# A change to a kernel

A Trainium2 kernel in raw Bass. Each change is traced through the code before it is run; then its result is given, and at the end why.

## The inputs

From the reference program:

~~~python
kernel_name = 'mk_seq_postln_d1_jaxref_r4_cb6094'
_drawn_inputs = setup_inputs
def setup_inputs(seed: int=0):
    np.random.seed(seed)
    _w = jnp.asarray
    def _L0_attn_setup():
        import jax, jax.numpy as jnp
        import numpy as np
        B, T, D = (4, 1024, 256)
        def _rmsnorm(y, w):
            return y * jax.lax.rsqrt(jnp.mean(y * y, axis=-1, keepdims=True) + 1e-06) * w
        key = jax.random.key(seed)
        ks = jax.random.split(key, 6)
        std = np.sqrt(2.0 / D).astype(np.float32)
        return {'x': jax.random.normal(ks[0], (B, T, D), dtype=jnp.float32), 'Wr': jax.random.normal(ks[1], (D, D), dtype=jnp.float32) * std, 'Wk': jax.random.normal(ks[2], (D, D), dtype=jnp.float32) * std, 'Wv': jax.random.normal(ks[3], (D, D), dtype=jnp.float32) * std, 'Wo': jax.random.normal(ks[4], (D, D), dtype=jnp.float32) * std, 'decay': jnp.ones((D,), dtype=jnp.float32) * 0.99, 'ln_w': jnp.ones((D,), dtype=jnp.float32)}
    _L0_attn_in = _L0_attn_setup()
    def _L0_ffn_setup():
        import jax, jax.numpy as jnp
        import numpy as np
        def _binarize(w):
            alpha = jax.lax.stop_gradient(jnp.mean(jnp.abs(w), axis=1, keepdims=True))
            bw = alpha * jnp.sign(w)
            return w + jax.lax.stop_gradient(bw - w)
        key = jax.random.key(seed)
        k1, k2, k3, k4, k5 = jax.random.split(key, 5)
        D, H = (256, 1024)
        x = jax.random.normal(k1, (64, 196, D), dtype=jnp.float32)
        w1 = jax.random.normal(k2, (H, D), dtype=jnp.float32) * 0.02
        b1 = jax.random.normal(k3, (H,), dtype=jnp.float32) * 0.02
        w2 = jax.random.normal(k4, (D, H), dtype=jnp.float32) * 0.02
        b2 = jax.random.normal(k5, (D,), dtype=jnp.float32) * 0.02
        return {'x': x, 'w1': w1, 'b1': b1, 'w2': w2, 'b2': b2}
    _L0_ffn_in = _L0_ffn_setup()
    _d = {'L0_attn_x': _L0_attn_in['x'], 'L0_attn_Wr': _L0_attn_in['Wr'], 'L0_attn_Wk': _L0_attn_in['Wk'], 'L0_attn_Wv': _L0_attn_in['Wv'], 'L0_attn_Wo': _L0_attn_in['Wo'], 'L0_attn_decay': _L0_attn_in['decay'], 'L0_attn_ln_w': _L0_attn_in['ln_w'], 'L0_ffn_w1': _L0_ffn_in['w1'], 'L0_ffn_b1': _L0_ffn_in['b1'], 'L0_ffn_w2': _L0_ffn_in['w2'], 'L0_ffn_b2': _L0_ffn_in['b2']}
    _x0 = _d['L0_attn_x']
    _d['L0_attn_x'] = jax.random.normal(jax.random.fold_in(jax.random.key(seed), 1), (8, 2048, 256), dtype=_x0.dtype)
    del _x0
    return _d
def setup_inputs(seed=0):
    import zlib
    import numpy as np
    out = dict(_drawn_inputs(seed))
    spreads = {'L0_attn_decay': (0.9900000095367432, 0.2), 'L0_attn_ln_w': (1.0, 0.2)}
    factors = {'L0_ffn_b1': 8.0, 'L0_ffn_b2': 2.923}
    for name, (base, spread) in spreads.items():
        noise = np.random.default_rng([zlib.crc32(name.encode()), seed]).standard_normal(out[name].shape)
        drawn = base * np.exp(spread * noise) if base else spread * noise
        out[name] = jnp.asarray(drawn.astype(out[name].dtype))
    for name, factor in factors.items():
        out[name] = (out[name] * factor).astype(out[name].dtype)
    return out
~~~

## The kernel

This version passes the check below. Parts that the changes do not touch are left out, as marked.

~~~python
import concourse.bass as bass
from concourse import mybir
from contextlib import ExitStack
P = 128
def postln_layer_kernel(nc, x, Wr, Wk, Wv, Wo, decay, ln_w, w1, b1, w2, b2, out):
    fp32, fp16, bf16 = mybir.dt.float32, mybir.dt.float16, mybir.dt.bfloat16
    ALU, ACT, AX = mybir.AluOpType, mybir.ActivationFunctionType, mybir.AxisListType
    B, T, D = x.shape
    H = w1.shape[0]
    CH = 512
    CPB = T // CH
    NCH = B * CPB
    TT = CH // P
    DC = D // P
    HC = H // P
# ... lines 16 to 21 left out
    EPS_RMS, EPS_LN = 1e-6, 1e-5
    CLIP_SCALE, LOG_CLIP = 1e-10, 23.025850929940457
    CLIP_DEC = 1e-7
# ... lines 25 to 27 left out
    with ctx:
        def sb(name, shape, dt=fp32):
            return ctx.enter_context(nc.sbuf_tensor(name, shape, dt))
        def sem(name):
            return ctx.enter_context(nc.semaphore(name))
        ident = sb("ident", [P, P])
        ones_col = sb("ones_col", [P, 1])
# ... lines 35 to 37 left out
        proj_hi = sb("proj_hi", [P, 3, DC, D], fp16)
        proj_lo = sb("proj_lo", [P, 3, DC, D], fp16)
        wo_hi = sb("wo_hi", [P, DC, D], fp16)
        wo_lo = sb("wo_lo", [P, DC, D], fp16)
# ... lines 42 to 45 left out
        b2_row = sb("b2_row", [P, TT, D])
        alpha2_row = sb("alpha2_row", [P, TT // 2, D])
        diag = sb("diag", [P, DC, P])
        fold = sb("fold", [P, TT, P // TT])
# ... lines 50 to 52 left out
        x_sq = sb("x_sq", [P, TT, D], bf16)
        hid_scale = sb("hid_scale", [P, 1])
        decay_f = sb("decay_f", [P, DC, CH])
        clip_g = sb("clip_g", [P, DC, T])
        w_inv = sb("w_inv", [P, 3])
        proj_in = sb("proj_in", [P, 3, DC, D])
        wo_in = sb("wo_in", [P, DC, D])
        w1_in = sb("w1_in", [P, HC, D])
        w2_in = sb("w2_in", [P, DC, H])
        w1_sgn = sb("w1_sgn", [P, HC, D], fp16)
        w2_sgn = sb("w2_sgn", [P, DC, H], fp16)
        steps = sb("steps", [P, T])
        rows = sb("rows", [2 * DC + HC, P])
        rows_c = sb("rows_c", [P, 2 * DC + HC])
        lnw_c = rows_c[:, DC:2 * DC]
        b1c = rows_c[:, 2 * DC:2 * DC + HC]
        dec_c = sb("dec_c", [P, 2, DC])
# ... lines 70 to 76 left out
        x_in = [sb(f"x_in{n}", [P, TT, D]) for n in range(CPB)]
        x_scl = sb("x_scl", [P, CPB, 5])
        x_root = sb("x_root", [P, 1])
        x_st = sb("x_st", [P, 2, TT, D], fp16)
        x_t = sb("x_t", [P, 2, TT, DC, P], fp16)
        x_hi, x_lo = x_t[:, 0], x_t[:, 1]
        r_tanh = sb("r_tanh", [P, DC, CH])
        k_sb = sb("k_sb", [P, DC, CH])
        kvg = sb("kvg", [P, DC, CH])
        state = [sb(f"state{n}", [P, DC, CH]) for n in range(2)]
        y = sb("y", [P, DC, CH])
        y_hi = sb("y_hi", [P, DC, CH], fp16)
        y_lo = sb("y_lo", [P, DC, CH], fp16)
# ... lines 90 to 94 left out
        y_sq = sb("y_sq", [P, DC, CH])
        y_sqs = sb("y_sqs", [P, CH])
        ms = sb("ms", [P, TT])
        root = sb("root", [P, TT])
        rms = sb("rms", [P, TT])
        u = sb("u", [P, TT, D])
# ... lines 101 to 106 left out
        res = [sb(f"res{n}", [P, TT, D]) for n in range(CPB)]
        x1_st = sb("x1_st", [P, 2, TT, D], fp16)
        x1_t = sb("x1_t", [P, 2, TT, DC, P], fp16)
        x1_hi, x1_lo = x1_t[:, 0], x1_t[:, 1]
        hid = sb("hid", [P, HC, CH])
        hid_hi = sb("hid_hi", [P, HC, CH], fp16)
        hid_lo = sb("hid_lo", [P, HC, CH], fp16)
# ... lines 114 to 123 left out
        z_t = w1_in[:, 0:TT, :]
        y_second = x1_st[:, :, :, :].rearrange("p s tt d -> p (s tt d)").bitcast(fp32).rearrange(
            "p (c t) -> p c t", c=DC)
        ps_o = ctx.enter_context(nc.psum_tensor("ps_o", [P, 2, CH], fp32))
        ps_f = ctx.enter_context(nc.psum_tensor("ps_f", [P, 2, CH], fp32))
        ps_r = ctx.enter_context(nc.psum_tensor("ps_r", [P, 3, CH], fp32))
        ps_s = ctx.enter_context(nc.psum_tensor("ps_s", [P, CH], fp32))
        f1_bank = [ps_f[:, 0, :], ps_f[:, 1, :], ps_r[:, 2, :]]
        NF = len(f1_bank)
        proj_bank = [ps_o[:, 0, :], ps_o[:, 1, :], ps_f[:, 0, :]]
        o_tok = ps_o[:, :, :].rearrange("p a (b d) -> p (a b) d", d=D)
        z_bank = [t[:, n, 0:D] for t in (ps_o, ps_r) for n in range(2)]
        o_last = ps_r[:, 0:2, :].rearrange("p a (b d) -> p (a b) d", d=D)
        x_bank, x_split = [ps_r[:, 1:3, :], ps_o, ps_f], [(x_hi, x_lo), (x1_hi, x1_lo), (x_hi, x_lo)]
        ps_sums = ps_s[:, 0:TT * TT]
# ... lines 139 to 141 left out
        ps_rows = ps_s[:, P // 2:P // 2 + 2 * DC + HC]
        ps_womax = ps_f[:, 0, 0:2]
        ps_arow = ps_s[:, CH - D:CH]
        w_max_16 = w_max[:, :].bitcast(bf16)[:, 1::2]
        s_proj_in = [sem(f"proj_in_s{n}") for n in range(3)]
        s_wo_in, s_w1_in, s_w2_in = (sem(n) for n in ("wo_in_s", "w1_in_s", "w2_in_s"))
        s_rows_in, s_rows_t, s_rows, s_b2_in = (sem(n) for n in ("rows_in_s", "rows_t_s", "rows_s", "b2_in_s"))
        s_zeroed, s_ident, s_const = sem("zeroed_s"), sem("ident_s"), sem("const_s")
        s_wmax, s_wsum = sem("wmax_s"), sem("wsum_s")
        s_setup_pe, s_setup_ev, s_setup_v, s_setup_a = (sem(n) for n in ("setup_pe", "setup_ev", "setup_v", "setup_a"))
# ... lines 152 to 158 stand in the diff
        s_xscl, s_xun = sem("xscl_s"), sem("xun_s")
        s_xtmp = sem("xtmp_s")
        s_tx, s_xh, s_xl, s_xt = sem("tx_s"), sem("xh_s"), sem("xl_s"), sem("xt_s")
        s_proj, s_r, s_kg, s_kvg = sem("proj_s"), sem("r_s"), sem("kg_s"), sem("kvg_s")
        s_scan, s_y, s_ysq, s_ysqs = sem("scan_s"), sem("y_s"), sem("ysq_s"), sem("ysqs_s")
        s_yq, s_yq2, s_yscl, s_yinv2, s_yh, s_yl = (sem(n) for n in (
            "yq_s", "yq2_s", "yscl_s", "yinv2_s", "yh_s", "yl_s"))
        s_bounds, s_xbounds = sem("bounds_s"), sem("xbounds_s")
        s_sums, s_root = sem("sums_s"), sem("root_s")
        s_fold, s_ypart, s_msall = sem("fold_s"), sem("ypart_s"), sem("msall_s")
        s_o, s_ms, s_rms, s_u = sem("o_s"), sem("ms_s"), sem("rms_s"), sem("u_s")
        s_ust, s_umv, s_uve, s_urstd = sem("ust_s"), sem("umv_s"), sem("uve_s"), sem("urstd_s")
        s_x1, s_t1, s_x1h, s_x1l, s_x1t = sem("x1_s"), sem("t1_s"), sem("x1h_s"), sem("x1l_s"), sem("x1t_s")
        s_hh_odd = sem("hh_odd_s")
        s_issued = sem("issued_s")
        s_f1, s_gelu, s_hh, s_hl = sem("f1_s"), sem("gelu_s"), sem("hh_s"), sem("hl_s")
        s_f2, s_zmul, s_x1b, s_zadd = sem("f2_s"), sem("zmul_s"), sem("x1b_s"), sem("zadd_s")
        s_diag, s_arow = sem("diag_s"), sem("arow_s")
        s_hidden, s_hread, s_row = sem("hidden_s"), sem("hidden_read_s"), sem("alpha2_row_s")
        s_xsq, s_xroot = sem("xsq_s"), sem("xroot_s")
        s_zst, s_zmv, s_zve, s_zrstd, s_zout = sem("zst_s"), sem("zmv_s"), sem("zve_s"), sem("zrstd_s"), sem("zout_s")
        s_zlast = sem("zlast_s")
        s_uneg, s_ushift = sem("uneg_s"), sem("ushift_s")
        s_zneg, s_zshift = sem("zneg_s"), sem("zshift_s")
        s_stored = [sem(f"stored_s{n}") for n in range(CPB)]
# ... lines 184 to 194 left out
        def banks(t):
            return t.rearrange("p a (b d) -> p (a b) d", d=D)
        def tile_groups(left):
            n = HC // 2 if left > 2 else 1
            return [slice(h, h + n) for h in range(0, HC, n)]
        POOL_TILES = [[2, 3], [1, 3, 5, 6]]
        ACT_TILES = [[h for h in range(HC) if h not in tiles] for tiles in POOL_TILES]
        pairs = [slice(h, h + 2) for h in range(0, HC, 2)]
        block = ctx.enter_context(nc.Block())
        @block.sync
# ... lines 205 to 210 stand in the diff
            load(1, 0, 1)
            sp.dma_start(wo_in[:, :, :], Wo.rearrange("(c p) d -> p c d", p=P)).then_inc(s_wo_in, 16)
            sp.dma_start(w1_in[:, :, :], w1.rearrange("(c p) d -> p c d", p=P)).then_inc(s_w1_in, 16)
            sp.dma_start(w2_in[:, :, :], w2.rearrange("(c p) h -> p c h", p=P)).then_inc(s_w2_in, 16)
            load(2, 0, 2)
            for n in range(CPB):
                sp.sem_inc(s_stored[n], 16)
            sp.sem_inc(s_zout, TT)
            sp.sem_inc(s_xt, 16)
            sp.sem_inc(s_x1t, 16)
            sp.sem_inc(s_zadd, 1)
            sp.dma_start(b2_row[:, :, :], b2.rearrange("(o n d) -> o n d", o=1, n=1).to_broadcast(
                [P, TT, D])).then_inc(s_b2_in, 16)
            load(3, 0, 3)
            sp.wait_ge(s_sgn, 1)
            sp.dma_start(w1T[:, :, :, :].rearrange("p hc dc t -> p (hc dc) t"),
                         w1_sgn[:, :, :].rearrange("p hc d -> p (hc d)"), transpose=True).then_inc(s_w1T, 16)
            sp.wait_ge(s_sgn2, 1)
            sp.dma_start(w2T[:, :, :, :].rearrange("p dc hc t -> p (dc hc) t"),
                         w2_sgn[:, :, :].rearrange("p dc h -> p (dc h)"), transpose=True).then_inc(s_w2T, 16)
            def transpose(dst, src):
                return sp.dma_start(dst[:, :, :, :, :].rearrange("p s tt dc t -> p (s tt dc) t"),
                                    src[:, :, :, :].rearrange("p s tt d -> p (s tt d)"), transpose=True)
            def step(i, b, j, left):
                if left > 4:
                    sp.wait_ge(s_u, TT * i + TT)
                    load(i + 4, b + 1, j)
                if left > 2:
                    sp.wait_ge(s_x1l, i + 2)
                    sp.wait_ge(s_f1, HC * i + HC)
                    sp.sem_inc(s_issued, 1)
                    transpose(x1_t, x1_st).then_inc(s_x1t, 16)
                if left > 3:
                    sp.wait_ge(s_xl, i + 4)
                    sp.wait_ge(s_proj, 6 * i + 18)
                    sp.sem_inc(s_issued, 1)
                    transpose(x_t, x_st).then_inc(s_xt, 16)
                if left == 1:
                    for part in (slice(0, 2), slice(2, 3), slice(3, TT)):
                        if part.stop <= TT // 2:
                            sp.wait_ge(s_zout, TT * i + TT + part.stop)
                        else:
                            sp.wait_ge(s_zlast, part.stop - TT // 2)
                        sp.dma_start(out_v[i][:, part], res[j][:, part, :]).then_inc(s_stored[j], 16)
            steps_of(sp, lambda: None, step)
            for n in range(CPB):
                sp.wait_ge(s_stored[n], 16 + 16 * B + (32 if n == CPB - 1 else 0))
        @block.tensor
        def _(pe):
            def transposes(dst, src, c, tts=range(TT)):
                for tt in tts:
                    for dc in range(DC):
                        last = nc.tensor.transpose(banks(dst)[:, tt, dc * P:(dc + 1) * P],
                                                   src[:, tt, dc * P:(dc + 1) * P], ident[:, :])
                return last
# ... lines 266 to 271 left out
            def R(c, first, looped=True, ecs=range(DC), slot=0, ms=range(3)):
# ... lines 273 to 277 left out
                for ec in ecs:
                    for m in ms:
# ... lines 280 to 292 left out
                        for w, xx in ((proj_hi, x_split[slot][0]), (proj_hi, x_split[slot][1]),
                                      (proj_lo, x_split[slot][0])):
                            if first and not ec and not m and n == DC:
                                pe.wait_ge(s_xl, c + 1)
                            if first and not ec and n == 2 * DC:
                                pe.wait_ge(s_setup_ev, m + 1)
                            for dc in range(DC):
                                last = nc.tensor.matmul(ps_r[:, m, :], w[:, m, dc, ec * P:(ec + 1) * P],
                                                        xx[:, :, dc, :], start=(n == 0), stop=(n == 3 * DC - 1))
# ... lines 302 to 316 stand in the diff
                elif k == 1:
                    pe.wait_ge(s_u, TT)
                def high(tt):
                    for dc in range(DC):
                        for n, w in enumerate((wo_hi, wo_lo)):
                            nc.tensor.matmul(dst[:, tt, :], y_hi[:, dc, tt * P:(tt + 1) * P], w[:, dc, :],
                                             start=(dc == 0 and n == 0), stop=False)
                def low(tt):
                    for dc in range(DC):
                        last = nc.tensor.matmul(dst[:, tt, :], y_lo[:, dc, tt * P:(tt + 1) * P], wo_hi[:, dc, :],
                                                start=False, stop=(dc == DC - 1))
                    return last
# ... lines 329 to 337 left out
            def T1(c, j, first):
                if not first:
                    pe.wait_ge(s_gelu, HC * c)
                for tt in range(TT):
                    pe.wait_ge(s_x1, TT * c + tt + 1)
                    last = transposes(ps_f[:, :, :], res[j], c, (tt,))
                last.then_inc(s_t1, 1)
            def F1(c, left, tiles=range(HC), moved=False, gates=2, sums_of=None):
# ... lines 346 to 349 left out
                for hc in tiles:
# ... lines 351 to 356 left out
                    if sums_of is not None:
                        pe.wait_ge(s_yq, sums_of + 1)
                        if left > 3:
                            pe.wait_ge(s_xtmp, sums_of + 3)
                    for dc in range(DC):
                        for n, xx in enumerate((x1_hi, x1_lo)):
                            last = nc.tensor.matmul(f1_bank[hc % NF], w1T[:, hc, dc, :],
                                                    xx[:, :, dc, :], start=(dc == 0 and n == 0),
                                                    stop=(dc == DC - 1 and n == 1))
                            if dc == DC - 1 and n == 1:
                                last.then_inc(s_f1, 1)
                            if sums_of is not None and dc == DC - 1 and n == 0:
                                sum_rows(sums_of)
# ... lines 370 to 376 left out
            def sum_bounds(c, left):
                pe.wait_ge(s_ysq, 2 * c + 2)
# ... lines 379 to 382 left out
                if left > 3:
                    pe.wait_ge(s_xtmp, c + 2)
# ... lines 385 to 390 left out
            def F2(c, left, pieces):
# ... lines 392 to 396 left out
                for tiles, hcs in pieces:
                    for hc in hcs:
                        if tiles[0] == 0:
                            pe.wait_ge(s_hl, HC * c + hc + 1)
                        for tt in tiles:
                            for n, hh in enumerate((hid_hi, hid_lo)):
                                last = nc.tensor.matmul(o_tok[:, tt, :], hh[:, hc, tt * P:(tt + 1) * P],
                                                        w2T[:, :, hc, :], start=(hc == 0 and n == 0),
                                                        stop=(hc == HC - 1 and n == 1))
                    if tiles[-1] % 2:
                        last.then_inc(s_f2, 1)
            def F2_last(c):
                pe.wait_ge(s_zmul, 2 * c)
                def products(tt, hcs):
                    for hc in hcs:
                        pe.wait_ge(s_hl, HC * c + hc + 1)
                        for n, hh in enumerate((hid_hi, hid_lo)):
                            last = nc.tensor.matmul(z_bank[tt], hh[:, hc, tt * P:(tt + 1) * P], w2T[:, :, hc, :],
                                                    start=(hc == 0 and n == 0), stop=(hc == HC - 1 and n == 1))
                        if hc == HC - 1:
                            last.then_inc(s_f2, 1)
# ... lines 418 to 428 left out
            def alpha2_to_row():
                pe.wait_ge(s_diag, 1)
                for dc in range(DC):
                    last = nc.tensor.matmul(ps_arow[:, dc * P:(dc + 1) * P], ones_sq[:, :], diag[:, dc, :],
                                            start=True, stop=True)
                last.then_inc(s_arow, 1)
            def proj_transposes(n):
                pe.wait_ge(s_proj_in[n], 16)
                for dc in range(DC):
                    for ec in range(DC):
                        last = nc.tensor.transpose(proj_bank[n][:, dc * D + ec * P:dc * D + (ec + 1) * P],
                                                   proj_in[:, n, ec, dc * P:(dc + 1) * P], ident[:, :])
                last.then_inc(s_setup_pe, 1)
            def wo_transposes():
                pe.wait_ge(s_wo_in, 16)
                for dc in range(DC):
                    for ec in range(DC):
                        last = nc.tensor.transpose(ps_f[:, 1, dc * D + ec * P:dc * D + (ec + 1) * P],
                                                   wo_in[:, ec, dc * P:(dc + 1) * P], ident[:, :])
                last.then_inc(s_setup_pe, 1)
            def prologue():
                n = 2 * DC + HC
                pe.wait_ge(s_ident, 1)
                pe.wait_ge(s_rows_in, 48)
                nc.tensor.transpose(ps_rows, rows[:, :], ident[0:n, 0:n]).then_inc(s_rows_t, 1)
# ... lines 454 to 458 left out
                pe.wait_ge(s_xtmp, 1)
# ... lines 460 to 465 left out
                R(0, True, looped=False, ecs=(0,), ms=(0,))
                pe.wait_ge(s_wscl, 2)
                sum_wmax(ps_wmax[:, 2:3], 2, 1, 3)
                R(0, True, looped=False, ecs=(0,), ms=(1,))
                R(0, True, looped=False, ecs=(0,), ms=(2,))
                pe.wait_ge(s_wscl, 3)
                sum_xbound(1)
                wo_transposes()
                TX(1, 0, 1, True, slot=1)
                sum_wmax(ps_womax, 3, 2, 5)
                R(0, True, looped=False, ecs=(1,))
                R(1, False, looped=False, ecs=(0,), slot=1)
# ... lines 478 to 483 stand in the diff
                idle_products(ps_f[:, 1, :], 6)
                R(2, False, looped=False, ecs=(1,), slot=2, ms=range(2))
                T1(0, 0, True)
                R(2, False, looped=False, ecs=(1,), slot=2, ms=(2,))
                pe.wait_ge(s_ms, 1)
                sum_wmax(ps_wmax[:, 5:6], 5, 1, 6)
                sum_bounds(1, NCH)
# ... lines 491 to 495 left out
                pe.wait_ge(s_ms, 2)
                idle_products(ps_s, 8)
                pe.wait_ge(s_xtmp, 4)
                alpha2_to_row()
                pe.wait_ge(s_w2T, 16)
            def step(i, b, j, left):
# ... lines 502 to 512 left out
                if left > 2:
                    pe.wait_ge(s_ms, i + 2)
# ... lines 515 to 527 left out
        def _(act):
# ... lines 529 to 533 left out
            def r_gates(c, j, ecs=range(DC)):
                act.wait_ge(s_xun, c + 1)
                for ec in ecs:
                    act.wait_ge(s_proj, 6 * c + 3 * ec + 3)
                    nc.scalar.activation(r_tanh[:, ec, :], ps_r[:, 2, :], ACT.Tanh,
                                         scale=x_scl[:, j, 4:5]).then_inc(s_r, 1)
            def ysq(c, ecs=range(DC), y=y):
                for ec in ecs:
                    act.wait_ge(s_y, 2 * c + ec + 1)
                    nc.scalar.activation(y_sq[:, ec, :], y[:, ec, :], ACT.Square,
                                         accum_out=bounds[:, ec:ec + 1]).then_inc(s_ysq, 1)
# ... lines 545 to 583 left out
                act.dma_start(out_v[c], res[j][:, :, :]).then_inc(s_stored[j], 16)
            def norm2(c, j, last=False):
                act.wait_ge(s_zshift, c + 1)
                for tt in range(TT // 2 if last else TT):
                    nc.scalar.activation(res[j][:, tt, :], res[j][:, tt, :], ACT.Identity,
                                         bias=z_shift[:, tt:tt + 1], scale=z_rstd[:, tt:tt + 1]).then_inc(s_zout, 1)
            def hh(c, part):
# ... lines 591 to 599 stand in the diff
            nc.scalar.activation(dec_c[:, 1, :], dec_c[:, 0, :], ACT.Ln).then_inc(s_setup_a, 1)
            act.wait_ge(s_const, 1)
            nc.scalar.activation(warm[:, :], ones_col[:, :], ACT.Exp)
            def proj_split_hi(n):
                act.wait_ge(s_setup_pe, n + 1)
                act.wait_ge(s_wscl, n + 1)
# ... lines 606 to 612 stand in the diff
            def wo_split_hi():
                act.wait_ge(s_setup_pe, 4)
                act.wait_ge(s_lnw, 1)
                for dc in range(DC):
                    nc.scalar.activation(wo_hi[:, dc, :], ps_f[:, 1, dc * D:(dc + 1) * D], ACT.Copy,
                                         scale=lnw_scl[:, dc:dc + 1]).then_inc(s_wo_hi, 1)
            def signs(src, dst, landed, done_s):
                act.wait_ge(landed, 16)
                nc.scalar.activation(dst[:, :, :], src[:, :, :], ACT.Sign).then_inc(done_s, 1)
            def alphas1():
                act.wait_ge(s_w1_in, 16)
                for hc in range(HC):
                    nc.scalar.activation(w1_in[:, hc, :], w1_in[:, hc, :], ACT.Abs,
# ... lines 626 to 635 left out
            def prologue():
                xh(0, 0)
                proj_split_hi(0)
                clip_table(0)
                proj_split_hi(1)
                clip_table(1)
                proj_split_hi(2)
                xsq(1, 0, 1)
# ... lines 644 to 650 stand in the diff
                ysq(0, (0,))
                ysq(0, (1,))
                r_gates(1, 1, (0,))
# ... lines 654 to 663 stand in the diff
                r_gates(2, 2, (0,))
                act.wait_ge(s_sgn2, 1)
                alphas2()
                x1h(0, 1)
                ysq(1, (1,), y=y_second)
                r_gates(2, 2, (1,))
                act.wait_ge(s_ready, 1)
# ... lines 671 to 684 left out
            def second_part(i, b, j, left):
                hh(i, tile_groups(left)[1])
                r_gates(i + 2, (j + 2) % CPB, (0,))
                norm1(i + 1, b + (j + 1) // CPB, (j + 1) % CPB)
                x1h_rows(i + 1, (j + 1) % CPB)
                r_gates(i + 2, (j + 2) % CPB, (1,))
                if left > 3:
                    xh_rows(i + 3, (j + 3) % CPB)
            def step(i, b, j, left):
# ... lines 694 to 706 left out
                elif left > 1:
# ... lines 708 to 711 left out
                    for part in tile_groups(left - 1):
                        if part.start > 3 or left == 2:
                            gelu(i + 1, range(part.start, part.stop))
                        if part.start in ACT_TILES[left == 2]:
                            hh(i + 1, part)
# ... lines 717 to 725 left out
        def _(dve):
# ... lines 727 to 731 left out
            def take_xbound(c, j):
                dve.wait_ge(s_xbounds, c + 1)
                nc.vector.tensor_scalar(x_scl[:, j, 1:2], ps_bounds[:, DC:DC + 1], TINY, 1.0 / TOP ** 2, ALU.max,
                                        ALU.mult).then_inc(s_xtmp, 1)
            def take_bounds(c, xj=None):
                dve.wait_ge(s_bounds, c + 1)
                nc.vector.tensor_reduce(y_q[:, 0:1], ps_bounds[:, 0:DC], AX.X, ALU.add).then_inc(s_yq, 1)
                if xj is not None:
                    nc.vector.tensor_scalar(x_scl[:, xj, 1:2], ps_bounds[:, DC:DC + 1], TINY, 1.0 / TOP ** 2, ALU.max,
                                            ALU.mult).then_inc(s_xtmp, 1)
                dve.wait_ge(s_yq, c + 1)
                nc.vector.tensor_scalar(y_q[:, 1:2], y_q[:, 0:1], 1.0 / YTOP ** 2, TINY, ALU.mult,
                                        ALU.max).then_inc(s_yq2, 1)
            def kvs(c, j, ec, between=None):
                dve.wait_ge(s_xun, c + 1)
                dve.wait_ge(s_proj, 6 * c + 3 * ec + 1)
                nc.vector.scalar_tensor_tensor(out=k_sb[:, ec, :], in0=ps_r[:, 0, :], scalar=x_scl[:, j, 2:3],
                                               in1=clip_g[:, ec, j * CH:(j + 1) * CH], op0=ALU.mult,
# ... lines 750 to 757 left out
            def scans(c, j, ec, y=y):
                dve.wait_ge(s_kvg, DC * c + ec + 1)
                dve.wait_ge(s_r, DC * c + ec + 1)
                first = state[(j + 1) % 2][:, ec, CH - 1:CH] if j % CPB else 0.0
                nc.vector.tensor_tensor_scan(state[j % 2][:, ec, :], decay_f[:, ec, :], kvg[:, ec, :], first,
                                             ALU.mult, ALU.add).then_inc(s_scan, 1)
                dve.wait_ge(s_scan, 2 * c + ec + 1)
                nc.vector.scalar_tensor_tensor(out=y[:, ec, :], in0=r_tanh[:, ec, :], scalar=1.0,
                                               in1=state[j % 2][:, ec, :], op0=ALU.add,
                                               op1=ALU.mult).then_inc(s_y, 1)
            def yl(c, y=y):
                dve.wait_ge(s_yh, c + 1)
                nc.vector.scalar_tensor_tensor(out=y_lo[:, :, :], in0=y[:, :, :], scalar=y_scl[:, :],
# ... lines 771 to 777 stand in the diff
            def mean_sq(c):
                dve.wait_ge(s_sums, c + 1)
# ... lines 780 to 787 stand in the diff
                    dve.wait_ge(s_x1, TT * c)
                for tt in range(TT):
                    if tt % 2 == 0:
                        dve.wait_ge(s_o, 2 * c + tt // 2 + 1)
                    nc.vector.scalar_tensor_tensor(out=u[:, tt, :], in0=src[:, tt, :], scalar=rms[:, tt:tt + 1],
                                                   in1=x_in[j][:, tt, :], op0=ALU.mult,
                                                   op1=ALU.add).then_inc(s_u, 1)
# ... lines 795 to 821 left out
            def hl(c, part, tail=None, first=False):
                if first:
                    dve.wait_ge(s_hh, part.stop)
                elif tail is None:
                    dve.wait_ge(s_hh, HC * c + (HC // 2 if part.stop <= HC // 2 else HC))
                elif part.start in POOL_TILES[tail]:
                    dve.wait_ge(s_hh_odd,  len(POOL_TILES[0]) * tail + POOL_TILES[tail].index(part.start) + 1)
                else:
                    dve.wait_ge(s_hh, HC * (NCH - 2) + len(ACT_TILES[0]) * tail +
                                ACT_TILES[tail].index(part.start) + 1)
                nc.vector.scalar_tensor_tensor(out=hid_lo[:, part, :], in0=hid[:, part, :], scalar=hid_scale[:, :],
                                               in1=hid_hi[:, part, :], op0=ALU.mult,
                                               op1=ALU.subtract).then_inc(s_hl, part.stop - part.start)
# ... lines 835 to 839 left out
            def zadd(c, j):
                dve.wait_ge(s_zmul, 2 * c + 2)
                dve.wait_ge(s_x1b, 16 * c + 16)
                nc.vector.tensor_tensor(res[j][:, :, :], z_t[:, :, :], res[j][:, :, :], ALU.add).then_inc(s_zadd, 1)
            def z_last(c, j):
                dve.wait_ge(s_x1b, 16 * c + 16)
                dve.wait_ge(s_zneg, c)
                for tts in ((0, 1), (2,), (3,)):
# ... lines 848 to 851 left out
                    for tt in tts:
                        dve.wait_ge(s_zmul, 2 * c + tt + 1)
                        nc.vector.tensor_tensor(res[j][:, tt, :], z_t[:, tt, :], res[j][:, tt, :],
                                                ALU.add).then_inc(s_zadd, 1)
# ... lines 856 to 878 left out
            chain = sem("dve_setup_chain")
# ... lines 880 to 888 left out
            def proj_scale(n):
                dve.wait_ge(s_wsum, n + 1)
                link(nc.vector.tensor_scalar(w_inv[:, n:n + 1], ps_wmax[:, n:n + 1], TINY, 1.0 / TOP, ALU.max, ALU.mult))
                nc.vector.reciprocal(w_scl[:, n:n + 1], w_inv[:, n:n + 1]).then_inc(s_wscl, 1)
            def proj_split_lo(n):
                dve.wait_ge(s_proj_hi, n + 1)
                nc.vector.scalar_tensor_tensor(out=proj_lo[:, n].rearrange("p c e -> p (c e)"), in0=proj_bank[n],
# ... lines 896 to 901 stand in the diff
            dve.wait_ge(s_fold, 1)
            nc.vector.tensor_scalar(quarter[:, :, :], quarters[:, :].rearrange("p (o q) -> p o q", o=1).to_broadcast(
                [P, TT, TT]), 1.0 / D, None, ALU.mult)
            nc.vector.tensor_reduce(fold[:, 0, :], ident[:, :].rearrange("p (q t) -> p t q", q=TT), AX.X,
                                    ALU.add).then_inc(s_fold, 1)
            def clip_logs(n):
                dve.wait_ge(s_const, 1)
                dve.wait_ge(s_setup_a, 2)
                part = slice(n * CH, (n + 1) * CH)
# ... lines 911 to 920 stand in the diff
                                           accum_out=bounds[:, DC:DC + 1]).then_inc(s_xsq, 1)
            proj_maximum(0)
            take_xbound(0, 0)
            clip_logs(0)
            proj_scale(0)
            proj_maximum(1)
            xl(0, 0)
            proj_scale(1)
            proj_split_lo(0)
            proj_maximum(2)
            clip_logs(1)
            proj_split_lo(1)
# ... lines 933 to 940 stand in the diff
                nc.vector.tensor_reduce(w_max[:, 3:4], wo_in[:, :, :], AX.XY, ALU.max,
# ... lines 942 to 947 stand in the diff
                link(nc.vector.tensor_scalar(w_max[:, 3:4], w_max[:, 3:4], w_max[:, 4:5], 1.0 / TOP, ALU.mult,
                                             ALU.mult))
                nc.vector.tensor_copy(wo_inv[:, :], w_max[:, 3:4])
                link(nc.vector.reciprocal(w_scl[:, 3:4], w_max[:, 3:4]))
                nc.vector.tensor_scalar(lnw_scl[:, :], lnw_c[:, :], w_scl[:, 3:4], None, ALU.mult).then_inc(s_lnw, 1)
            def wo_split_lo():
                dve.wait_ge(s_wo_hi, DC)
                for dc in range(DC):
                    last = nc.vector.scalar_tensor_tensor(out=wo_lo[:, dc, :], in0=ps_f[:, 1, dc * D:(dc + 1) * D],
                                                          scalar=lnw_scl[:, dc:dc + 1], in1=wo_hi[:, dc, :],
                                                          op0=ALU.mult, op1=ALU.subtract)
                last.then_inc(s_setup_v, 1)
            def hidden_bound():
                dve.wait_ge(s_alpha, HC)
                dve.wait_ge(s_rows, 1)
                link(nc.vector.scalar_tensor_tensor(out=hid_bound[:, 0, :], in0=b1c[:, :], scalar=-1.0,
                                                    in1=b1c[:, :], op0=ALU.mult, op1=ALU.max))
                link(nc.vector.tensor_tensor(hid_bound[:, 1, :], hid_bound[:, 0, :], alpha1[:, :], ALU.add))
                nc.vector.tensor_reduce(w_max[:, 5:6], hid_bound[:, 1, :], AX.X, ALU.max).then_inc(s_wmax, 1)
                nc.vector.tensor_scalar_mul(f1_scale[:, :], alpha1[:, :], 1.0 / (D * X1S)).then_inc(s_ready, 1)
# ... lines 968 to 970 left out
                dve.wait_ge(s_hread, 1)
                link(nc.vector.reciprocal(w_scl[:, 5:6], w_max[:, 5:6]))
                nc.vector.tensor_scalar_mul(hid_scale[:, :], w_scl[:, 5:6], HTOP).then_inc(s_ready, 1)
                dve.wait_ge(s_alpha, HC + DC)
                nc.vector.tensor_scalar(alpha2[:, :], alpha2[:, :], w_max[:, 5:6], 1.0 / (H * HTOP), ALU.mult,
                                        ALU.mult).then_inc(s_hidden, 1)
            def prologue():
# ... lines 978 to 984 stand in the diff
                wo_scale()
# ... lines 986 to 999 stand in the diff
                dve.wait_ge(s_exp, 3 * DC)
                kvs(2, 2, 0)
                norm1(0, 0, 0)
                scans(1, 1, 1, y_second)
                hidden_bound()
                x1l(0)
# ... lines 1006 to 1014 stand in the diff
                kvs(2, 2, 1)
                norm1(1, 0, 1)
                hl(0, pairs[1], first=True)
                hl(0, pairs[2], first=True)
                x1l_rows(1, 1)
                hl(0, pairs[3], first=True)
                scans(2, 2, 1)
                dve.wait_ge(s_row, TT // 2)
            def first_part(i, b, j, left):
                parts = tile_groups(left)
                if left == 2:
                    for part in parts[:2]:
                        hl(i, part, 0)
                residual1(i + 1, (j + 1) % CPB, o_tok if left > 2 else o_last)
                if left > 2:
                    ustats(i + 1)
                    kvs(i + 2, (j + 2) % CPB, 0, between=lambda: hl(i, pairs[0]))
                    for part in pairs[1:]:
                        hl(i, part)
# ... lines 1034 to 1037 left out
                else:
                    ustats(i + 1)
                    for part in parts[2:]:
                        hl(i, part, 0)
                    zstats(i - 1, (j - 1) % CPB)
                    x1l(i + 1)
            def step(i, b, j, left):
# ... lines 1045 to 1052 left out
                if left > 2:
                    block_sums(i + 2)
                if left > 1:
                    zadd(i, j)
                if left > 2:
                    yl(i + 2)
                    mean_sq(i + 2)
# ... lines 1060 to 1066 left out
                if left == 2:
                    for part in tile_groups(left - 1):
                        hl(i + 1, part, 1)
            steps_of(dve, prologue, step)
        @block.gpsimd
        def _(pool):
            def scales(c, j):
                pool.wait_ge(s_xtmp, c + 1)
                nc.gpsimd.tensor_tensor(x_scl[:, j, 0:1], x_scl[:, j, 1:2], neg_half[:, 0:1], ALU.pow).then_inc(s_xscl, 1)
            def unscales(c, j):
# ... lines 1077 to 1079 left out
                nc.gpsimd.tensor_tensor(x_scl[:, j, 2:5], w_inv[:, :],
                                        x_root[:, :].to_broadcast([P, 3]), ALU.mult).then_inc(s_xun, 1)
            def x1b(c, j):
# ... lines 1083 to 1085 left out
                pool.dma_start(res[j][:, :, :], b2_row[:, :, :], accum_op=ALU.add).then_inc(s_x1b, 16)
            def y_scale(c):
                pool.wait_ge(s_yq2, c + 1)
                nc.gpsimd.tensor_tensor(y_roots[:, :], y_q[:, 1:2].to_broadcast([P, 2]), halves[:, :],
# ... lines 1090 to 1093 left out
            def ysqs(c):
                pool.wait_ge(s_ysq, 2 * c + 2)
                nc.gpsimd.tensor_tensor(y_sqs[:, :], y_sq[:, 0, :], y_sq[:, 1, :], ALU.add).then_inc(s_ysqs, 1)
            def diagonal():
                pool.wait_ge(s_hidden, 1)
                for dc in range(DC):
                    last = nc.gpsimd.tensor_scalar(diag[:, dc, :], ident[:, :], alpha2[:, dc:dc + 1], 1.0, ALU.mult,
                                                   ALU.mult)
                last.then_inc(s_diag, 1)
            def root_rms(c):
                pool.wait_ge(s_ms, c + 1)
                nc.gpsimd.tensor_tensor(root[:, :], ms[:, :], neg_half[:, :], ALU.pow).then_inc(s_root, 1)
                pool.wait_ge(s_root, c + 1)
                pool.wait_ge(s_yinv2, c + 1)
                nc.gpsimd.tensor_tensor(rms[:, :], root[:, :], y_inv[:, :].to_broadcast([P, TT]),
                                        ALU.mult).then_inc(s_rms, 1)
            def root_u(c, shifted=False):
                pool.wait_ge(s_umv, TT * c + TT)
                stand_alone(pool)
                nc.gpsimd.tensor_scalar(u_ve[:, :], u_mv[:, :, 1], EPS_LN, 1.0, ALU.add, ALU.mult).then_inc(s_uve, 1)
# ... lines 1114 to 1120 left out
            def hh_odd(c, part):
                pool.wait_ge(s_gelu, HC * c + part.stop)
                nc.gpsimd.tensor_scalar(hid_hi[:, part, :], hid[:, part, :], hid_scale[:, :], 1.0, ALU.mult,
                                        ALU.mult).then_inc(s_hh_odd, 1)
            def root_z(c):
# ... lines 1126 to 1128 left out
                nc.gpsimd.tensor_scalar(z_ve[:, :], z_mv[:, :, 1], EPS_LN, 1.0, ALU.add, ALU.mult).then_inc(s_zve, 1)
# ... lines 1130 to 1135 left out
            def root_z_half(c, half):
                cols = slice(2 * half, 2 * half + 2)
# ... lines 1138 to 1140 left out
                nc.gpsimd.tensor_scalar(z_ve[:, cols], z_mv[:, cols, 1], EPS_LN, 1.0, ALU.add,
# ... lines 1142 to 1152 left out
            nc.gpsimd.memset(ones_col[:, :], 1.0)
# ... lines 1154 to 1156 left out
            nc.gpsimd.memset(neg_one[:, :], -1.0)
            nc.gpsimd.memset(halves[:, 0:1], -0.5)
            nc.gpsimd.memset(halves[:, 1:2], 0.5)
            pool.wait_ge(s_zeroed, 1)
            nc.gpsimd.affine_select(out=ident[:, :], in_=ident[:, :], compare_op=ALU.not_equal, fill=1.0, base=0,
                                    pattern=[[-1, P]], channel_multiplier=1).then_inc(s_ident, 1)
            nc.gpsimd.memset(log_clip[:, :], LOG_CLIP)
# ... lines 1164 to 1189 stand in the diff
                diagonal()
                root_rms(1)
                unscales(3, 3)
                pool.wait_ge(s_b2_in, 16)
                x1b(0, 0)
                root_u(1, True)
            def step(i, b, j, left):
                if left == 2:
                    x1b(i + 1, (j + 1) % CPB)
                if left > 2:
                    ysqs(i + 2)
# ... lines 1201 to 1204 left out
                if left in (2, 3):
                    for h in POOL_TILES[left == 2]:
                        hh_odd(i + 1, slice(h, h + 1))
# ... lines 1208 to 1243 left out
~~~

## The check

Each version is built for the chip and then run in the instruction-level simulator with its race detector on. The run must end, and the outputs must be finite and agree with the reference within bounds. A version can fail by a data race, a semaphore race, a deadlock, NaN or inf, wrong values, a read of memory that it has not written, or a refusal by the build. The simulator fills memory that was never written with NaN and refuses most reads of bytes that still belong to an earlier tile.

## Change 1, to the kernel above

~~~diff
--- before.py
+++ after.py
@@ -152,7 +152,7 @@
         s_sgn, s_sgn2, s_ready = sem("sgn_s"), sem("sgn2_s"), sem("weights_ready_s")
         s_w1T, s_w2T = sem("w1T_s"), sem("w2T_s")
         s_winv, s_wscl, s_proj_hi, s_alpha = sem("winv_s"), sem("wscl_s"), sem("proj_hi_s"), sem("alpha_s")
-        s_clip, s_exp = sem("clip_s"), sem("exp_s")
+        s_clip, s_exp, s_clip_late = sem("clip_s"), sem("exp_s"), sem("clip_late_s")
         s_lnw, s_wo_hi = sem("lnw_s"), sem("wo_hi_s")
         s_passed = [sem("passed_pool_s"), sem("passed_dve_s")]
         s_x_in = [sem(f"x_in_s{n}") for n in range(CPB)]
@@ -205,6 +205,9 @@
         def _(sp):
             def load(c, b, j):
                 sp.dma_start(x_in[j][:, :, :], x_v[c]).then_inc(s_x_in[j], 16)
+            for row, w in ((0, decay), (DC, ln_w), (2 * DC, b1)):
+                n = HC if row == 2 * DC else DC
+                sp.dma_start(rows[row:row + n, :], w.rearrange("(c p) -> c p", p=P)).then_inc(s_rows_in, 16)
             load(0, 0, 0)
             for n, w in enumerate((Wk, Wv, Wr)):
                 sp.dma_start(proj_in[:, n], w.rearrange("(c p) d -> p c d", p=P)).then_inc(s_proj_in[n], 16)
@@ -302,15 +305,23 @@
                                 n += 1
                         last.then_inc(s_proj, 1)
             def sum_rows(c):
-                pe.wait_ge(s_ypart, c + 1)
+                pe.wait_ge(s_ypart, c - 1)
                 nc.tensor.matmul(ps_sums, fold[:, :, :].rearrange("p q t -> p (q t)"),
                                  y_part[:, :, :].rearrange("p tt q -> p (tt q)"), start=True,
                                  stop=True).then_inc(s_sums, 1)
+            def sum_squares(c):
+                pe.wait_ge(s_yq, c + 1)
+                pe.wait_ge(s_ysq, 2 * c + 2)
+                for tt in range(TT):
+                    for dc in range(DC):
+                        last = nc.tensor.matmul(ps_sums[:, tt:tt + 1], y_sq[:, dc, tt * P:(tt + 1) * P],
+                                                ones_col[:, :], start=(dc == 0), stop=(dc == DC - 1))
+                last.then_inc(s_sums, 1)
             def O(c, k, last_chunk=False):
                 dst = o_last if last_chunk else o_tok
                 pe.wait_ge(s_yq, c + 1)
-                if k < 2:
-                    sum_rows(c)
+                if k == 1:
+                    sum_squares(c)
                 pe.wait_ge(s_yh, c + 1)
                 if k >= 2 and not last_chunk:
                     pe.wait_ge(s_zmul, 2 * c - 2)
@@ -478,6 +489,7 @@
                 sum_bounds(0, NCH)
                 pe.wait_ge(s_setup_v, 2)
                 TX(2, 0, 2, True, slot=2)
+                sum_squares(0)
                 R(1, False, looped=False, ecs=(1,), slot=1)
                 O(0, 0)
                 R(2, False, looped=False, ecs=(0,), slot=2)
@@ -591,9 +603,6 @@
                 act.wait_ge(s_gelu, HC * c + part.stop)
                 nc.scalar.activation(hid_hi[:, part, :], hid[:, part, :], ACT.Copy,
                                      scale=hid_scale[:, :]).then_inc(s_hh, part.stop - part.start)
-            for row, w in ((0, decay), (DC, ln_w), (2 * DC, b1)):
-                n = HC if row == 2 * DC else DC
-                act.dma_start(rows[row:row + n, :], w.rearrange("(c p) -> c p", p=P)).then_inc(s_rows_in, 16)
             act.wait_ge(s_rows, 1)
             nc.scalar.activation(dec_c[:, 0, :], rows_c[:, 0:DC], ACT.Sigmoid).then_inc(s_setup_a, 1)
             act.wait_ge(s_setup_v, 1)
@@ -606,7 +615,10 @@
                 nc.scalar.activation(proj_hi[:, n].rearrange("p c e -> p (c e)"), proj_bank[n], ACT.Copy,
                                      scale=w_scl[:, n:n + 1]).then_inc(s_proj_hi, 1)
             def clip_table(n):
-                act.wait_ge(s_clip, DC * n + DC)
+                if n < 2:
+                    act.wait_ge(s_clip, DC * n + DC)
+                else:
+                    act.wait_ge(s_clip_late, DC * n - DC)
                 for dc in range(DC):
                     part = clip_g[:, dc, n * CH:(n + 1) * CH]
                     nc.scalar.activation(part, part, ACT.Exp, bias=log_clip[:, :]).then_inc(s_exp, 1)
@@ -644,7 +656,6 @@
                 r_gates(0, 0, (0,))
                 clip_table(2)
                 xh(1, 1, slot=1)
-                signs(w1_in, w1_sgn, s_w1_in, s_sgn)
                 xsq(2, 0, 2)
                 r_gates(0, 0, (1,))
                 wo_split_hi()
@@ -654,10 +665,11 @@
                 yh(0)
                 xh(2, 2, slot=2)
                 clip_table(3)
+                signs(w1_in, w1_sgn, s_w1_in, s_sgn)
                 nc.scalar.activation(warm[:, :], ones_col[:, :], ACT.Gelu)
                 r_gates(1, 1, (1,))
                 signs(w2_in, w2_sgn, s_w2_in, s_sgn2)
-                act.wait_ge(s_ysqs, 1)
+                act.wait_ge(s_sums, 1)
                 ysq(1, (0,), y=y_second)
                 xsq(3, 0, 3, looped=True)
                 alphas1()
@@ -771,7 +783,7 @@
                                                in1=y_hi[:, :, :], op0=ALU.mult,
                                                op1=ALU.subtract).then_inc(s_yl, 1)
             def block_sums(c):
-                dve.wait_ge(s_ysqs, c + 1)
+                dve.wait_ge(s_ysqs, c - 1)
                 nc.vector.tensor_reduce(y_part[:, :, :].rearrange("p tt q -> p (tt q)"),
                                         y_sqs[:, :].rearrange("p (b t) -> p b t", t=P // TT), AX.X, ALU.add,
                                         apply_transpose=True).then_inc(s_ypart, 1)
@@ -780,8 +792,12 @@
                 nc.vector.scalar_tensor_tensor(out=ms_all[:, :, :], in0=ps_sums.rearrange("p (tt q) -> p tt q", q=TT),
                                                scalar=4.0 * EPS_RMS * D, in1=quarter[:, :, :], op0=ALU.add,
                                                op1=ALU.mult).then_inc(s_msall, 1)
-                dve.wait_ge(s_msall, c + 1)
+                dve.wait_ge(s_msall, c - 1)
                 nc.vector.tensor_reduce(ms[:, :], ms_all[:, :, :], AX.X, ALU.add).then_inc(s_ms, 1)
+            def mean_first(c):
+                dve.wait_ge(s_sums, c + 1)
+                nc.vector.tensor_scalar(ms[:, :], ps_sums[:, 0:TT], 1.0 / D, 4.0 * EPS_RMS, ALU.mult,
+                                        ALU.add).then_inc(s_ms, 1)
             def residual1(c, j, src=o_tok, first=False):
                 dve.wait_ge(s_rms, c + 1)
                 if not first:
@@ -896,6 +912,10 @@
                                                scalar=w_scl[:, n:n + 1],
                                                in1=proj_hi[:, n].rearrange("p c e -> p (c e)"), op0=ALU.mult,
                                                op1=ALU.subtract).then_inc(s_setup_ev, 1)
+            dve.wait_ge(s_rows_t, 1)
+            nc.vector.tensor_copy(rows_c[:, :], ps_rows).then_inc(s_rows, 1)
+            dve.wait_ge(s_setup_a, 1)
+            nc.vector.tensor_scalar_max(dec_c[:, 0, :], dec_c[:, 0, :], CLIP_DEC).then_inc(s_setup_v, 1)
             dve.wait_ge(s_ident, 1)
             nc.vector.tensor_reduce(quarters[:, :], ident[:, :].rearrange("p (q t) -> p q t", q=TT), AX.X,
                                     ALU.add).then_inc(s_fold, 1)
@@ -911,10 +931,6 @@
                 for dc in range(DC):
                     nc.vector.tensor_scalar(clip_g[:, dc, part], steps[:, part], dec_c[:, 1, dc:dc + 1], -LOG_CLIP,
                                             ALU.mult, ALU.min).then_inc(s_clip, 1)
-            dve.wait_ge(s_rows_t, 1)
-            nc.vector.tensor_copy(rows_c[:, :], ps_rows).then_inc(s_rows, 1)
-            dve.wait_ge(s_setup_a, 1)
-            nc.vector.tensor_scalar_max(dec_c[:, 0, :], dec_c[:, 0, :], CLIP_DEC).then_inc(s_setup_v, 1)
             dve.wait_ge(s_x_in[0], 16)
             nc.vector.scalar_tensor_tensor(out=x_sq[:, :, :], in0=x_in[0][:, :, :], scalar=1.0, in1=x_in[0][:, :, :],
                                            op0=ALU.mult, op1=ALU.mult,
@@ -933,8 +949,6 @@
             proj_scale(2)
             dve.wait_ge(s_wscl, 3)
             nc.vector.tensor_scalar_mul(w_inv[:, 2:3], w_inv[:, 2:3], 0.5).then_inc(s_winv, 1)
-            clip_logs(2)
-            proj_split_lo(2)
             def wo_maxima():
                 dve.wait_ge(s_wo_in, 16)
                 dve.wait_ge(s_rows, 1)
@@ -942,6 +956,8 @@
                                         apply_absolute_value=True).then_inc(s_wmax, 1)
                 nc.vector.tensor_reduce(w_max[:, 4:5], lnw_c[:, :], AX.X, ALU.max,
                                         apply_absolute_value=True).then_inc(s_wmax, 1)
+            wo_maxima()
+            proj_split_lo(2)
             def wo_scale():
                 dve.wait_ge(s_wsum, 4)
                 link(nc.vector.tensor_scalar_max(w_max[:, 3:5], ps_womax, TINY_ROOT))
@@ -978,7 +994,6 @@
                 dve.wait_ge(s_exp, DC)
                 kvs(0, 0, 0)
                 take_xbound(1, 1)
-                wo_maxima()
                 scans(0, 0, 0)
                 xl(1, 1, slot=1)
                 kvs(0, 0, 1)
@@ -986,14 +1001,12 @@
                 scans(0, 0, 1)
                 wo_split_lo()
                 take_bounds(0, 2)
-                clip_logs(3)
                 dve.wait_ge(s_exp, 2 * DC)
                 kvs(1, 1, 0)
                 scans(1, 1, 0, y_second)
-                block_sums(0)
+                mean_first(0)
                 yl(0)
                 xl(2, 2, slot=2)
-                mean_sq(0)
                 kvs(1, 1, 1)
                 residual1(0, 0, first=True)
                 ustats(0)
@@ -1006,9 +1019,8 @@
                 take_bounds(1, 3)
                 hidden_scale()
                 scans(2, 2, 0)
-                block_sums(1)
                 yl(1, y_second)
-                mean_sq(1)
+                mean_first(1)
                 hl(0, pairs[0], first=True)
                 residual1(1, 1)
                 ustats(1)
@@ -1164,26 +1176,32 @@
             nc.gpsimd.iota(steps[:, :], [[1, T]], base=0, channel_multiplier=0,
                            allow_small_or_imprecise_dtypes=True).then_inc(s_const, 1)
             pool.wait_ge(s_const, 1)
-            pool.wait_ge(s_fold, 2)
-            nc.gpsimd.tensor_copy(fold[:, 1:TT, :], fold[:, 0:1, :].to_broadcast([P, TT - 1, P // TT]))
             pool.wait_ge(s_setup_v, 1)
             for dc in range(DC):
                 nc.gpsimd.tensor_scalar(decay_f[:, dc, :], steps[:, 0:CH], 0.0, dec_c[:, 0, dc:dc + 1],
                                         ALU.mult, ALU.add)
             scales(0, 0)
+            pool.wait_ge(s_fold, 2)
+            nc.gpsimd.tensor_copy(fold[:, 1:TT, :], fold[:, 0:1, :].to_broadcast([P, TT - 1, P // TT]))
+            def clip_logs_late(n):
+                pool.wait_ge(s_setup_a, 2)
+                part = slice(n * CH, (n + 1) * CH)
+                for dc in range(DC):
+                    nc.gpsimd.tensor_scalar(clip_g[:, dc, part], steps[:, part], dec_c[:, 1, dc:dc + 1], -LOG_CLIP,
+                                            ALU.mult, ALU.min).then_inc(s_clip_late, 1)
+            clip_logs_late(2)
             pool.wait_ge(s_winv, 1)
             unscales(0, 0)
             def prologue():
                 scales(1, 1)
                 unscales(1, 1)
-                ysqs(0)
+                clip_logs_late(3)
                 y_scale(0)
                 y_unscale(0)
                 scales(2, 2)
                 unscales(2, 2)
                 root_rms(0)
                 root_u(0)
-                ysqs(1)
                 y_scale(1)
                 y_unscale(1)
                 scales(3, 3)
~~~

### Trace

1. Hunks in order.
- New semaphore `s_clip_late`.
- The three `rows` loads (`s_rows_in`) move from the ACT queue to SP.
- `sum_rows` waits `s_ypart >= c - 1`. New `sum_squares(c)` writes `ps_sums[:, tt]` from `y_sq` and `ones_col`. `O` calls it for `k == 1`, and the prologue calls `sum_squares(0)` after `TX(2, ...)`.
- `clip_table` waits `s_clip_late` for n of 2 and 3.
- The w1 `signs` moves later; `ysq(1, (0,))` waits `s_sums` in place of `s_ysqs`.
- `block_sums` and `mean_sq` waits become `c - 1`; new `mean_first`.
- DVE: the `rows_c` copy moves ahead of the fold setup, `wo_maxima` moves earlier, `clip_logs(2)` and `clip_logs(3)` go, and `mean_first` replaces `block_sums`/`mean_sq` for chunks 0 and 1.
- Pool: the fold copy moves, `clip_logs_late` is added, `ysqs(0)` and `ysqs(1)` go.

2. Sizes: DC=2, TT=4, HC=8, CH=512, CPB=4, NCH=32. Row loads: SP issues them first, with 3 x 16 = 48 increments, and PE waits `s_rows_in, 48`. The destination slices 0:2, 2:4 and 4:12 are disjoint. This closes.

3. Are the shifted counts right? `ysqs(2)` is now the first increment of `s_ysqs`, giving 1, and `block_sums(2)` waits 2 - 1 = 1. `s_ypart` reaches 1 and `sum_rows(2)` waits 1. `s_msall` reaches 1 in `mean_sq(2)`, which waits 1. `s_sums` gets 1 and 2 from `sum_squares`, then 3 from `sum_rows(2)`; `mean_sq(2)` waits 3. For chunk 31 the values are 30 on the shifted semaphores and 32 on `s_sums`. `s_ms` still gains one per chunk. The printed counts agree.

4. Is the arithmetic the same? `sum_squares` has a stationary block of 128 channels by 128 tokens and a [128, 1] moving operand of ones, so column tt holds the sum of y squared for token tt*P+p. `O` uses the same token slice of `y_hi`, so the rows of `u[:, tt]` match. `mean_first` forms sum/D + 4*EPS, which the old quarter-masked sum of (sum + 4*EPS*D)/D also gave. Each column closes its two-matmul group before the next `start` clears the bank's bits. Values hold.

5. Does `ones_col` exist in time? Pool memsets it before the constants and before `s_const`. ACT waits `s_const, 1` long before any `s_ysq`, and PE waits `s_ysq`. This closes.

6. Clip tables. Pool waits `s_setup_a, 2`, which covers `dec_c[:, 1]`, and `s_const` for `steps`. Each call adds 2, and `clip_table(2)` and `clip_table(3)` wait 2 and 4. DVE still serves n of 0 and 1 with `s_clip` at 2 and 4. All operands are SBUF fp32, so Pool may take them. DVE reads chunk 2's table after `s_exp, 3 * DC`. This closes.

7. Could the setup order deadlock? DVE waits `s_rows_t`, which needs `s_ident` and the rows; then `s_setup_a, 1`, which needs only `s_rows`. Pool waits `s_setup_v, 1`, which no longer stands behind the fold, and later `s_fold, 2`. `wo_maxima` waits a DMA and `s_rows`; its increments still take `s_wmax` from 3 to 5 before PE's `sum_wmax(ps_womax, 3, 2, 5)`. No cycle appears.

8. The moved `signs` still precedes `alphas1` on ACT, so w1 is read before Abs overwrites it. SP's wait on `s_sgn` delays only the transposes and steps.

9. Is `y_sq` overwritten early? `ysq(1, (0,))` waits `s_sums, 1`, the completion of chunk 0's eight matmuls. ACT reaches that wait after `r_gates(1, 1, (1,))`, whose matmuls follow `sum_squares(0)` on PE, so no cycle. The guard for `ysq(2)` is in left-out lines.

10. What orders `sum_squares` against other engines in bank `ps_s`? The old `sum_rows(c)` waited `s_ypart, c + 1`, raised by a DVE instruction placed after `take_bounds(c, ...)`. The new helper waits only `s_yq, c + 1` and `s_ysq, 2 * c + 2`.
 `take_bounds(0, 2)` issues the reduce of `ps_bounds[:, 0:DC]` with `s_yq` to 1, and only then the read of `ps_bounds[:, DC:DC + 1]` with `s_xtmp` to 3. The `s_yq` increment belongs to the first read, so it says nothing about the second.

11. Does an earlier PE wait cover `s_xtmp` 3? `sum_bounds(0, NCH)` waits 2. `s_setup_v, 2` comes from `wo_split_lo`, ahead of `take_bounds(0, 2)` on DVE. The body of `TX` is left out, but it transposes `x_in`, and its eight transposes give only time. So `sum_squares(0)` is unordered by the printed lines with that read.

12. The same at chunk 1, by the printed lines. `take_bounds(1, 3)` raises `s_yq` to 2 and then reads column DC, taking `s_xtmp` to 4. `hidden_scale` follows on DVE, with its first lines left out. `O(1, 1)` starts `sum_squares(1)` on `s_yq, 2` and `s_ysq, 4`; the latter was already met for `sum_bounds(1, NCH)`. The printed `pe.wait_ge(s_xtmp, 4)` stands after `pe.wait_ge(s_ms, 2)`, and `s_ms` 2 itself needs the result of `sum_squares(1)`, so it comes too late. The old `s_ypart` 2 stood after both DVE blocks.

13. Is `ps_bounds` in `ps_s`? Its definition is left out. `ps_o`, `ps_f`, `ps_r` and `ps_s` take 2+2+3+1 = 8 banks, so it is a slice of one of them. `F1` puts `pe.wait_ge(s_xtmp, sums_of + 3)` before `sum_rows`, which writes `ps_s`, exactly in the case where `take_bounds` has an `xj`. That fits `ps_bounds` lying in `ps_s`. The Trainium skill's PSUM page states that TensorE writing and VectorE reading one bank and quadrant together raises `PSUM_COLLISION` even at disjoint columns, and that semaphores must guard by bank. Different columns do not save this.

14. After the write, `mean_first` waits `s_sums`, and PE's next printed `ps_s` writes wait `s_ms` 1 or 2. That side closes.

15. Weighing: the counts, arithmetic, clip tables and setup order hold. The fault met first is `sum_squares(0)` against DVE's second `ps_bounds` read, then, by the printed lines, `sum_squares(1)` against the same read and probably `hidden_scale`. Removing `block_sums` took away the only printed ordering. The left-out bank slice and the lines before `O(1, 1)` leave some doubt. The forecast is a PSUM bank conflict.

Verdict before the run: it fails with a data race (chance of passing: 35 in 100).

### Result

The version failed with a data race.

~~~text
PsumBankConflict: PSUM bank conflict (core 0): PE WRITE(ps_s) and the earlier DVE READ(ps_s) both use PSUM bank 7, partitions 0-31, and nothing orders them: the earlier instruction is DVE instruction #46 and engine PE is only synchronized with DVE instructions through #45.
Prior Instruction I-3051 : DVE TensorScalarPtr out=[dt.float32@x_scl_set+11:[[20, 128], [1, 1]]] in=[dt.float32@ps_s_set+18:[[512, 128], [1, 1]], 0.000000000000000000000000000001, 0.000000003725290298461914] op0=AluOpType.max reverse0=False op1=AluOpType.mult reverse1=False apply_transpose=False is_tensor_scalar_addr=False is_scalar_tensor_tensor=False is_tensor_tensor_scan=False negate_second_output=False  update:S[xtmp_s]++1
Current Instruction I-381 :  PE Matmult wait:S[ysq_s]>=2 out=[dt.float32@ps_s_set:[[512, 128], [1, 1]]] in=[dt.float32@ones_col_set:[[1, 128], [1, 1]], dt.float32@y_sq_set:[[1024, 128], [1, 128]]] start_tensor_calc=True stop_tensor_calc=False tile_size=(128, 128) tile_position=(0, 0) 
~~~

## Trying a fix

Steps 10 and 11 found this: DVE #46 reads `ps_s` column 18 and raises `xtmp_s`, while PE matmul I-381, the start of `sum_squares(0)`, is ordered only through #45, the `s_yq` reduce. Step 12's chunk 1 twin gets the same wait, plus `s_hidden` for `hidden_scale`'s likely bank read.

~~~diff
--- before.py
+++ after.py
@@ -312,4 +312,7 @@
             def sum_squares(c):
                 pe.wait_ge(s_yq, c + 1)
+                pe.wait_ge(s_xtmp, c + 3)
+                if c == 1:
+                    pe.wait_ge(s_hidden, 1)
                 pe.wait_ge(s_ysq, 2 * c + 2)
                 for tt in range(TT):
~~~

`s_xtmp` reaches 3 and 4 at the second reads of `take_bounds(0, 2)` and `take_bounds(1, 3)`, so each wait covers its read. `s_hidden` follows all of `hidden_scale`, whose alpha inputs precede the `s_ysq` count of 4 on ACT, so no cycle shows. The remaining risk is a hidden second fault: a left-out wait on the shifted counts, or a left-out guard of `y_sq` for chunk 2. That risk weighs less than the direct cure. Chance of passing: 76 in 100.

The patched version failed with a data race.

~~~text
RaceCondition: Single-core race (core 0)
WRITE(w1_in) without proper synchronization with prior op READ(w1_in) which is Activation instruction #28, but this WRITE is only synchronized with Activation instructions through #23.
Prior Instruction I-2307 : ACT Activation wait:S[w1_in_s]>=16 out=[dt.float16@w1_sgn_set:[[2048, 128], [1, 2048]]] in=[dt.float32@w1_in_set:[[2048, 128], [1, 2048]], 0, 1, 0] func=ActivationFunctionType.Sign  update:S[sgn_s]++1
Current Instruction I-2322 : ACT Activation wait:S[w1_in_s]>=16 out=[dt.float32@w1_in_set:[[2048, 128], [1, 256]], dt.float32@alpha1_set:[[8, 128], [1, 1]]] in=[dt.float32@w1_in_set:[[2048, 128], [1, 256]], 0, 1, 0] func=ActivationFunctionType.Abs  update:S[alpha_s]++1
~~~

### A second try, on top of the first

The first fault is gone and another that it hid now shows. I-2307, Activation #28, is the `Sign` of `signs(w1_in, w1_sgn, s_w1_in, s_sgn)`: it reads all of `w1_in` and raises `sgn_s`. I-2322 is the `Abs` in `alphas1`, which writes `w1_in` in place. Its own wait is only `w1_in_s` at 16, and the ACT instruction's earlier waits cover ACT through #23. Change 1 moved `signs` behind `clip_table(3)`, past what those waits reach; step 8 relied on queue order alone. A repair has to make the write wait for the completed read. `s_sgn` is raised by that read, and SP already waits for 1. The wait belongs in `alphas1`, so the moved line stays; `alphas2` already follows `act.wait_ge(s_sgn2, 1)`.

~~~diff
--- before.py
+++ after.py
@@ -637,4 +637,5 @@
             def alphas1():
                 act.wait_ge(s_w1_in, 16)
+                act.wait_ge(s_sgn, 1)
                 for hc in range(HC):
                     nc.scalar.activation(w1_in[:, hc, :], w1_in[:, hc, :], ACT.Abs,
~~~

The wait counts the one increment of `s_sgn`, raised by #28 earlier in the same ACT queue, so it orders all eight `Abs` writes after the read and cannot deadlock. SP's wait for the same count is untouched. The remaining risk is a third fault behind this one, such as a reuse of `y_sq` for chunk 2 guarded in left-out lines. The printed lines show none, so passing is likelier than not. Chance of passing: 80 in 100.

The patched version passed the check.

The pass confirms both orderings together; the patched version was not run on a chip. `s_xtmp` and `s_sgn` cure the two faults and keep the change. `s_hidden`, chosen for left-out lines, is not proven: `sum_squares(1)` now waits for the end of `hidden_scale` on DVE, which gives up that overlap and is likely more order than needed. The chunk 1 pair was not tested alone. The wait for `s_sgn` could also stand directly before the call of `alphas1`.

## Why change 1 failed

For the first fault, the Trainium skill's PSUM page gives the rule: semaphores must guard PSUM by bank and quadrant, whatever the columns. Before the change, `sum_rows(0)` waited for `s_ypart` 1, raised by `block_sums(0)`, which stands after `take_bounds(0, 2)` on DVE. A chip could be harmed whenever the write and the read overlap (not run).

The second fault has another rule. The check does not take the order of ACT's queue as proof that the earlier `Sign` read is complete, so here the `Abs` write in place over bytes that `Sign` reads needs a wait or an explicit drain that covers that read. Before the change, `signs(w1_in, w1_sgn, s_w1_in, s_sgn)` stood ahead of `ysq(0, (0,))` and `ysq(0, (1,))`. ACT's wait for `s_ysqs` 1 came after both squares, through Pool, and so covered the `Sign` as well. The new wait for `s_sums` 1 still covers those squares, but the moved `Sign` stands behind them. The runs do not show whether this second overlap could do harm on a chip.

The trace in hindsight. The forecast was right about the fault met first. Steps 10 and 11 decided it, and they hold. Step 13 rested on the left-out definition of `ps_bounds`; the message settles it, with column `DC` at offset 18 of `ps_s` in bank 7. Step 12's second pair, `sum_squares(1)` against `take_bounds(1, 3)`, is unordered by the printed lines but was not run unguarded. Step 15's "probably `hidden_scale`" remains a guess about left-out lines.

The trace missed the second fault. Step 8 is the false step: it took the places of `signs` and `alphas1` in ACT's queue as proof that w1 is read before `Abs` overwrites it, and did not ask which wait covers the completed `Sign` once it has moved. The patched version's pass fits the counts, the arithmetic, the clip tables and the setup order of steps 3 to 7, and step 9.

To carry over. When a change moves a PE write of a shared PSUM bank to an earlier wait, list every VectorE or ScalarE access, read or write, to the same bank and quadrant that must come before the new write and that PE's waits no longer cover. On each of the two engines, wait for the last such access, whatever columns it touches. When a change moves a read later in its own queue, ask again which wait covers its completion before the bytes are overwritten; here queue order alone did not satisfy the check.
